# Layer-0 table sums moved to accumulating DMAs into `acc`, and per-batch centring of layers 1 to 3 replaced by a centred W1

A Trainium2 kernel in raw Bass, reviewed for correctness before it was run.

## The reference

~~~python
import numpy as np
import jax
import jax.numpy as jnp
def _softmax(x, axis=-1):
    return jax.nn.softmax(x, axis=axis)
def _gelu(x):
    return jax.nn.gelu(x, approximate=True)
def _silu(x):
    return jax.nn.silu(x)
def _sigmoid(x):
    return jax.nn.sigmoid(x)
def _layernorm(x, axis=-1, eps=1e-05):
    m = jnp.mean(x, axis=axis, keepdims=True)
    v = jnp.var(x, axis=axis, keepdims=True)
    return (x - m) / jnp.sqrt(v + eps)
def _scatter_add(tgt, idx, src, axis=0):
    return tgt.at[idx].add(src)
def _segment_sum(src, seg, n):
    return jax.ops.segment_sum(src, seg, n)
kernel_name = 'mk_gnn_resnorm_d4_gnn_r16_92e58b'
def setup_inputs(seed: int=0):
    np.random.seed(seed)
    _w = jnp.asarray
    def _rec_inputs():
        import jax
        import jax.numpy as jnp
        _gk = jax.random.key(seed)
        x = 0.0002542 + 0.9999 * jax.random.normal(jax.random.fold_in(_gk, 1), (12500, 64), jnp.float32)
        src = jax.random.randint(jax.random.fold_in(_gk, 2), (400000,), 0, 12500, jnp.int32)
        dst = jnp.minimum((12500 * jax.random.uniform(jax.random.fold_in(_gk, 3), (400000,)) ** 2.0).astype(jnp.int32), 199999)
        _o = jnp.argsort(dst, stable=True)
        src = src[_o]
        dst = dst[_o]
        edge_type_2 = jax.random.randint(jax.random.fold_in(_gk, 13), (400000,), 0, 2, jnp.int32)
        edge_weight = jax.random.uniform(jax.random.fold_in(_gk, 14), (400000,), jnp.float32, 0.0, 0.999999)
        edge_weight_n2 = jax.random.uniform(jax.random.fold_in(_gk, 15), (400000,), jnp.float32, 0.0, 0.999999)
        return (x, src, dst, edge_type_2, edge_weight, edge_weight_n2)
    x, src, dst, edge_type_2, edge_weight, edge_weight_n2 = _rec_inputs()
    def _L0_gnn_setup():
        import jax, jax.numpy as jnp
        import numpy as np
        N_ENTITIES = 12500
        N_RELATIONS = 2
        EMBED_DIM = 64
        N_EDGES = 125000
        key = jax.random.key(seed)
        k1, k2, k3, k4, k5, k6, k7, k8 = jax.random.split(key, 8)
        edge_index = jax.random.randint(k1, (2, N_EDGES), 0, N_ENTITIES, dtype=jnp.int32)
        edge_type = jax.random.randint(k2, (N_EDGES,), 0, N_RELATIONS, dtype=jnp.int32)
        entity_emb = jax.random.normal(k3, (N_ENTITIES, EMBED_DIM), dtype=jnp.float32)
        relation_emb = jax.random.normal(k4, (N_RELATIONS, EMBED_DIM), dtype=jnp.float32)
        att_w = jax.random.normal(k5, (2 * EMBED_DIM, 1), dtype=jnp.float32) * 0.08
        att_b = jax.random.normal(k6, (1,), dtype=jnp.float32) * 0.08
        W_w = jax.random.normal(k7, (EMBED_DIM, EMBED_DIM), dtype=jnp.float32) * 0.12
        W_b = jax.random.normal(k8, (EMBED_DIM,), dtype=jnp.float32) * 0.12
        return {'edge_index': edge_index, 'edge_type': edge_type, 'entity_emb': entity_emb, 'relation_emb': relation_emb, 'att_w': att_w, 'att_b': att_b, 'W_w': W_w, 'W_b': W_b}
    _L0_gnn_all = _L0_gnn_setup()
    _L0_gnn_in = {k: v for k, v in _L0_gnn_all.items() if k in ('relation_emb', 'att_w', 'att_b', 'W_w', 'W_b')}
    del _L0_gnn_all
    def _L1_gnn_setup():
        import jax, jax.numpy as jnp
        import numpy as np
        N_NODES = 6250
        N_EDGES = 100000
        IN_FEATS = 64
        OUT_FEATS = 64
        key = jax.random.key(seed)
        k_x, k_src, k_dst, k_w = jax.random.split(key, 4)
        x = jax.random.normal(k_x, (N_NODES, IN_FEATS), dtype=jnp.float32)
        src = jax.random.randint(k_src, (N_EDGES,), 0, N_NODES, dtype=jnp.int64)
        dst = jax.random.randint(k_dst, (N_EDGES,), 0, N_NODES, dtype=jnp.int64)
        bound = 1.0 / np.sqrt(IN_FEATS)
        W = jax.random.uniform(k_w, (OUT_FEATS, IN_FEATS), dtype=jnp.float32, minval=-bound, maxval=bound)
        b = jnp.zeros((OUT_FEATS,), dtype=jnp.float32)
        return {'x': x, 'src': src, 'dst': dst, 'W': W, 'b': b}
    _L1_gnn_all = _L1_gnn_setup()
    _L1_gnn_in = {k: v for k, v in _L1_gnn_all.items() if k in ('W', 'b')}
    del _L1_gnn_all
    def _L2_gnn_setup():
        import jax, jax.numpy as jnp
        import numpy as np
        N_NODES = 3125
        N_EDGES = 100000
        N_FEAT = 64
        key = jax.random.key(seed)
        k1, k2, k3 = jax.random.split(key, 3)
        x = jax.random.normal(k1, (N_NODES, N_FEAT), dtype=jnp.float32)
        edge_index = jax.random.randint(k2, (2, N_EDGES), 0, N_NODES, dtype=jnp.int64)
        edge_weights = jax.random.uniform(k3, (N_EDGES,), dtype=jnp.float32)
        return {'x': x, 'edge_index': edge_index, 'edge_weights': edge_weights}
    _L2_gnn_all = _L2_gnn_setup()
    _L2_gnn_in = {k: v for k, v in _L2_gnn_all.items() if k in ()}
    del _L2_gnn_all
    def _L3_gnn_setup():
        import jax, jax.numpy as jnp
        import numpy as np
        N_NODES = 6250
        N_EDGES = 100000
        D_FEAT = 64
        key = jax.random.key(seed)
        k1, k2, k3, k4 = jax.random.split(key, 4)
        inputs = jax.random.normal(k1, (N_NODES, D_FEAT), dtype=jnp.float32)
        eidx = jax.random.randint(k2, (2, N_EDGES), 0, N_NODES, dtype=jnp.int32)
        enorm = jax.random.uniform(k3, (N_EDGES,), dtype=jnp.float32)
        esgn = jax.random.normal(k4, (N_EDGES,), dtype=jnp.float32)
        return {'inputs': inputs, 'eidx': eidx, 'enorm': enorm, 'esgn': esgn}
    _L3_gnn_all = _L3_gnn_setup()
    _L3_gnn_in = {k: v for k, v in _L3_gnn_all.items() if k in ()}
    del _L3_gnn_all
    return {'x': x, 'src': src, 'dst': dst, 'edge_type_2': edge_type_2, 'edge_weight': edge_weight, 'edge_weight_n2': edge_weight_n2, 'L0_gnn_relation_emb': _L0_gnn_in['relation_emb'], 'L0_gnn_att_w': _L0_gnn_in['att_w'], 'L0_gnn_att_b': _L0_gnn_in['att_b'], 'L0_gnn_W_w': _L0_gnn_in['W_w'], 'L0_gnn_W_b': _L0_gnn_in['W_b'], 'L1_gnn_W': _L1_gnn_in['W'], 'L1_gnn_b': _L1_gnn_in['b']}
def reference(x, src, dst, edge_type_2, edge_weight, edge_weight_n2, L0_gnn_relation_emb, L0_gnn_att_w, L0_gnn_att_b, L0_gnn_W_w, L0_gnn_W_b, L1_gnn_W, L1_gnn_b):
    import jax
    import jax.numpy as jnp
    def _L0_gnn_ref(edge_index, edge_type, entity_emb, relation_emb, att_w, att_b, W_w, W_b):
        import jax, jax.numpy as jnp
        import numpy as np
        N_ENTITIES = 12500
        N_RELATIONS = 2
        EMBED_DIM = 64
        N_EDGES = 125000
        head = entity_emb[edge_index[0]]
        tail = entity_emb[edge_index[1]]
        rel = relation_emb[edge_type]
        head_rel = jnp.concatenate([head, rel], axis=-1)
        att_scores = jax.nn.sigmoid(head_rel @ att_w + att_b)
        neighbor_emb = att_scores * tail
        aggr_emb = jax.ops.segment_sum(neighbor_emb, edge_index[0], num_segments=N_ENTITIES)
        return jnp.tanh(aggr_emb @ W_w.T + W_b)
    def _L1_gnn_ref(x, src, dst, W, b):
        import jax, jax.numpy as jnp
        import numpy as np
        N_NODES = 6250
        N_EDGES = 100000
        IN_FEATS = 64
        OUT_FEATS = 64
        n = x.shape[0]
        agg = jax.ops.segment_sum(x[src], dst, num_segments=n)
        deg = jax.ops.segment_sum(jnp.ones(src.shape, x.dtype), dst, num_segments=n)
        h = jnp.where(deg[:, None] > 0, agg, x)
        return h @ W.T + b
    def _L2_gnn_ref(x, edge_index, edge_weights):
        import jax, jax.numpy as jnp
        import numpy as np
        N_NODES = 3125
        N_EDGES = 100000
        N_FEAT = 64
        src = edge_index[0]
        tgt = edge_index[1]
        messages = x[src] * edge_weights[:, None]
        out = jax.ops.segment_sum(messages, tgt, num_segments=x.shape[0])
        return out
    def _L3_gnn_ref(inputs, eidx, enorm, esgn):
        import jax, jax.numpy as jnp
        import numpy as np
        N_NODES = 6250
        N_EDGES = 100000
        D_FEAT = 64
        sidx, tidx = (eidx[0], eidx[1])
        message = inputs[sidx] * (esgn * enorm)[:, None]
        res = jax.ops.segment_sum(message, tidx, num_segments=inputs.shape[0])
        return res
    edge_index = jnp.stack([src, dst])
    x = _layernorm(x + _L0_gnn_ref(edge_index, edge_type_2, x, L0_gnn_relation_emb, L0_gnn_att_w, L0_gnn_att_b, L0_gnn_W_w, L0_gnn_W_b), axis=-1)
    x = _layernorm(x + _L1_gnn_ref(x, src, dst, L1_gnn_W, L1_gnn_b), axis=-1)
    x = _layernorm(x + _L2_gnn_ref(x, edge_index, edge_weight), axis=-1)
    x = _layernorm(x + _L3_gnn_ref(x, edge_index, edge_weight, edge_weight_n2), axis=-1)
    return x
_drawn_inputs = setup_inputs
def setup_inputs(seed=0):
    import zlib
    import numpy as np
    out = dict(_drawn_inputs(seed))
    spreads = {'L1_gnn_b': (0.0, 0.1)}
    factors = {}
    for name, (base, spread) in spreads.items():
        noise = np.random.default_rng([zlib.crc32(name.encode()), seed]).standard_normal(out[name].shape)
        drawn = base * np.exp(spread * noise) if base else spread * noise
        out[name] = jnp.asarray(drawn.astype(out[name].dtype))
    for name, factor in factors.items():
        out[name] = (out[name] * factor).astype(out[name].dtype)
    return out
~~~

## The kernel before

This version passed the check below.

Parts that the change does not touch are left out, as marked.

~~~python
import concourse.bass as bass
from concourse import mybir
from concourse.alu_op_type import AluOpType as ALU
from contextlib import ExitStack
F32, I32, I16, BF16 = mybir.dt.float32, mybir.dt.int32, mybir.dt.int16, mybir.dt.bfloat16
ACT = mybir.ActivationFunctionType
AX = mybir.AxisListType
ds = bass.ds
P = 128
N, F, E = 12500, 64, 400000
C = E // P
GC = 5
NG = C // GC
Q = 125
CQ = C // Q
HQ = CQ // GC
GE = GC * P
T = (N + P - 1) // P
NP = T * P
LAST = N - (T - 1) * P
BT_ = 7
NB = T // BT_
BN = BT_ * P
KEYS = 2 * NP
ROWS = KEYS + P
EPS = 1e-5
NTAB = 3
XW = F + 1
CD = 1350
NT = (C - CD) // GC
G0 = CD // GC
D = 5
DT = D * T
WD = 64
WC = 94
FAR = 65536.0
NOWHERE = 1048576.0
R = 6
OHR = 3
BR = 10
PSD = 4
FZ = 14
# ... lines 43 to 45 left out
MSGS = 2
IDXS = 4
PARTS = [(0, 200, (5,), 4), (200, 300, (3, 2), 4), (300, 500, (2, 2, 1), 4), (500, 700, (1, 1, 1, 1, 1), 3),
         (700, 1050, (1, 1, 1, 1, 1), 4), (1050, CD, (1, 1, 1, 1, 1), D)]
BLOCKS = [(g + sum(parts[:i]), k) for a, b, parts, _ in PARTS for g in range(a, b, GC) for i, k in enumerate(parts)]
NBLK = len(BLOCKS)
BLOCK_OF = [b for b, (_, k) in enumerate(BLOCKS) for _ in range(k)]
def rows_of(c):
    return next((d for _, b, _, d in PARTS if c < b), WD)
ROWS_OF = [rows_of(c) for c, _ in BLOCKS]
# ... lines 56 to 64 left out
SEGS, SEG_OF = segments(NBLK, WC, 4)
NSEG = len(SEGS) - 1
SEGS0, SEG_OF0 = segments(NB0, WD, 6)
NS0 = len(SEGS0) - 1
def slots(seg_of, block_cost, zone_cost, zones_per, slots_n, first):
    blocks_n, segs_n = len(seg_of), seg_of[-1] + 1
    per = (sum(block_cost) + segs_n * zones_per * zone_cost) / (slots_n - 6 - first)
# ... lines 72 to 113 left out
BLOCK_END, ZONE_END = trailing_slots(
    [max(0.17 * k * d, 0.12 * k * d + 0.14 * d + 0.2) for (_, k), d in zip(BLOCKS, ROWS_OF)], 1.5)
QD, QT = 170, 45
NQD, NQT = -(-CD // QD), -(-NT // QT)
# ... lines 118 to 120 left out
NU = -(-T // 4)
# ... lines 122 to 129 left out
NCB = CD - C0
XB_AT = [min(n for n in range(NT0) if BLOCK0_END[n + 1] > SEGS0[s_]) for s_ in range(NS0)]
def landed(n):
    return [16 * (1 + len(range(k, n, NTAB))) for k in range(NTAB)]
def xw_loads(n):
    return 16 * sum(GC if G00 + m < G0 else 1 for m in range(n % 2, n + 1, 2))
SLICES = [(0, 28), (28, 56), (56, 84), (84, T)]
ACC_CLEARS = [(0, 8), (8, 12), (12, NB)]
def acc_cleared(l):
    return NB - 1 + len(ACC_CLEARS) * l
ZONES = [(z * T // FZ, (z + 1) * T // FZ) for z in range(FZ)]
def program(nc, x, src, dst, edge_type_2, edge_weight, edge_weight_n2, rel, att_w, att_b, W0, b0, W1, b1, out):
    ctx = ExitStack()
    with ctx:
        def sb(name, shape, dt=F32):
            return ctx.enter_context(nc.sbuf_tensor(name, shape, dt))
        def sem(name):
            return ctx.enter_context(nc.semaphore(name))
        tables = [nc.dram_tensor(f"table{k}", (ROWS, F), F32, kind="Internal").ap() for k in range(NTAB)]
        xt = [nc.dram_tensor(f"xt{l}", (NP, F), F32, kind="Internal").ap() for l in range(3)]
        key_rows = nc.dram_tensor("key_rows", (NG, GE), I16, kind="Internal").ap()
        cmin_d = nc.dram_tensor("cmin_d", (1, C), I32, kind="Internal").ap()
        base_d = nc.dram_tensor("base_d", (1, C), F32, kind="Internal").ap()
        bad_d = nc.dram_tensor("bad_d", (E,), F32, kind="Internal").ap()
        nbad_d = nc.dram_tensor("nbad_d", (1, 4 * NG), I32, kind="Internal").ap()
        nq_d = nc.dram_tensor("nq_d", (1, Q), F32, kind="Internal").ap()
        src_d, dst_d = (nc.dram_tensor(f"{n}_d", (P, C), F32, kind="Internal").ap() for n in ("src", "dst"))
        deg_d = nc.dram_tensor("deg_d", (1, NP), F32, kind="Internal").ap()
        w_d = nc.dram_tensor("w_d", (2, P, C), F32, kind="Internal").ap()
        AR = 11700
# ... lines 160 to 186 left out
        GW = GC * XW
        gbuf = arena[:, 0:R * GW]
        OW = GC * WD
# ... lines 190 to 217 left out
        lower = sb("lower", [P, P], BF16)
        trash_i = sb("trash_i", [P, 1], I32)
        trash_f = sb("trash_f", [P, 1])
        w_in = sb("w_in", [F, 2 * F])
        w0T = sb("w0T", [F + 1, F])
        w1T = sb("w1T", [F + 1, F])
        attw = sb("attw", [P, 2 * F])
        relb = sb("relb", [P, 2 * F])
        attb = sb("attb", [P, 1])
        relc = sb("relc", [P, 2])
        att = sb("att", [P, 2 * T])
        alone, no_deg = att[:, 0:T], att[:, T:2 * T]
        zatt = sb("zatt", [P, T])
# ... lines 231 to 246 left out
        rows0 = 3125 + 3 * ND
        segb0, boff0 = (arena[0:1, rows0 + k * ND0:rows0 + k * ND0 + NB0] for k in range(2))
        gmin = arena[0:1, rows0 + 2 * ND0:rows0 + 2 * ND0 + NT]
        rows1 = rows0 + 2 * ND0 + NTT
        sbase, sbase0 = arena[0:1, rows1:rows1 + NSEG], arena[0:1, rows1 + 64:rows1 + 64 + NS0]
        nq_row = stat[0:1, 0:Q]
        STAGED = AR + 2 * CQ * P + 2 * NTAB * BN
        offs_i, offs0_i, cols_i, bases_i, bases0_i, cbase_i = (
            dinfo[:, sum(m[:k]):sum(m[:k + 1])] for m in [(ND, ND0, NTT, 64, 32, padded(NCB))] for k in range(6))
        si = y[:, 0:CD].bitcast(I32)
        badr = r_src
        kd = dst_l[:, 0:CD]
        nslo = src_i[:, 0:CD].bitcast(F32)
        nkt = key_f[:, 0:C0]
        DENSE_AT = 9730
        dense = [mem[:, DENSE_AT + p * WC * T:DENSE_AT + (p + 1) * WC * T] for p in range(2)]
        LISTS_AT = DENSE_AT + 2 * WC * T
        kd_q, nslo_q, wd_q, src_q, dst_q, wt_q = ([mem[:, at + p * n:at + (p + 1) * n] for p in range(2)] for n, at in (
            [(QD, LISTS_AT + 2 * k * QD) for k in range(3)] + [(QT * GC, LISTS_AT + 6 * QD + 2 * k * QT * GC) for k in range(3)]))
        assert LISTS_AT + 6 * (QD + QT * GC) <= AR + 2 * CQ * P + 4 * C
        win = big[:, 0:2 * WD * T]
        stage = [big[:, 2 * CQ * P + p * NTAB * BN:2 * CQ * P + (p + 1) * NTAB * BN] for p in range(2)]
        ps = ctx.enter_context(nc.psum_tensor("ps", [P, 4096], F32))
        BK = 512
        ps_bt = ps[0:WD, 0:GE]
        ps_m = ps[:, 2 * BK:2 * BK + GC * F]
        ps_pair = [ps[:, (3 + 2 * p) * BK:(5 + 2 * p) * BK] for p in range(2)]
        ps_tr0 = [ps[:, (3 + p) * BK:(4 + p) * BK] for p in range(2)]
# ... lines 275 to 283 left out
        ps_dg = ps[:, 6 * BK:6 * BK + T]
        const_done, ld_dst, ld_st, ld_w, ld_c, ld_x, xpad = (sem(n) for n in (
            "const_done", "ld_dst", "ld_st", "ld_w", "ld_c", "ld_x", "xpad"))
        key16_done, keyrow_w, list_done, tr_done, dch, zeros_done = (sem(n) for n in (
            "key16_done", "keyrow_w", "list_done", "tr_done", "dch", "zeros_done"))
        ev = [sem("ev_dve"), sem("ev_act")]
        wt_ps, wt_done = sem("wt_ps"), sem("wt_done")
        keyb_in = [sem(f"keyb_in{p}") for p in range(2)]
        xw_in = [sem(f"xw_in{p}") for p in range(2)]
        xb_in = [sem(f"xb_in{p}") for p in range(2)]
        same_done, bt_done, bts_done, m_done, msg_done, idx_done, rep_done = (sem(n) for n in (
            "same_done", "bt_done", "bts_done", "m_done", "msg_done", "idx_done", "rep_done"))
        scat = [sem(f"scat{k}") for k in range(NTAB)]
# ... lines 297 to 299 left out
            "at_ps", "at_done", "s_sum", "s_add", "win_cleared", "codes_done", "xb_zero"))
        w_saved, keys_done, lists_saved, dense_zero = (sem(n) for n in (
            "w_saved", "keys_done", "lists_saved", "dense_zero"))
        dl_in, tl_in = ([sem(f"{n}{p}") for p in range(2)] for n in ("dl_in", "tl_in"))
        z_done, zt_ps = ([sem(f"{n}{l}") for l in range(2)] for n in ("z_done", "zt_ps"))
        zt_sb, b_done, own_add, deg_ps = (sem(n) for n in ("zt_sb", "b_done", "own_add", "deg_ps"))
        tab_sum, th_done, y_done = sem("tab_sum"), sem("th_done"), sem("y_done")
        tb_in = [sem(f"tb_in{p}") for p in range(2)]
        cmin_done, row_w, row_l, base_done, rows_done = (sem(n) for n in (
            "cmin_done", "row_w", "row_l", "base_done", "rows_done"))
        bad_done, bad_w, nb_done, nq_w, nq_l, tot_done = (sem(n) for n in (
            "bad_done", "bad_w", "nb_done", "nq_w", "nq_l", "tot_done"))
        passed = sem("passed")
# ... lines 313 to 358 left out
            return a.rearrange("p (q t) -> p t q", t=CQ)
        lists = [(r_src, src_i), (r_key, key_f), (r_w, w1_c), (r_w2, w12_c), (r_dst, dst_l)]
        batches = [(a, t, min(4, CQ - t)) for a in range(5) for t in range(0, CQ, 4)]
        per_list = len(batches) // 5
        def ps_tr(b):
            return ps[:, (b % 4) * BK:(b % 4) * BK + 4 * Q].rearrange("p (t q) -> p t q", q=Q)
        def evacuated(b):
            return [(b + 1) // 2, b // 2]
        def evacuate(eng, copy, which, b0, b1):
            for b in range(b0, b1):
                if b % 2 == which:
                    a, t, n = batches[b]
                    eng.wait_ge(tr_done, b + 1)
# ... lines 372 to 374 left out
        def _(sp):
            def rows(a):
                return a.rearrange("(q e) -> q e", q=Q)
            def load_list(to, a, done):
                for lo, hi in ((0, 112), (112, Q)):
                    sp.dma_start(to[lo:hi, :], rows(a)[lo:hi, :]).then_inc(done, 16)
            load_list(r_dst.bitcast(I32), dst, ld_dst)
            load_list(r_src.bitcast(I32), src, ld_st)
# ... lines 383 to 401 left out
            for n in range(NT0):
# ... lines 403 to 406 left out
                sp.dma_start(keyb[:, n % 2 * GE:(n % 2 + 1) * GE],
                             key_rows[g:g + 1, :].to_broadcast([P, GE])).then_inc(keyb_in[n % 2], 16)
                if n >= 2:
                    sp.wait_ge(m_done, n - 1)
# ... lines 411 to 433 left out
                for s_ in range(NS0):
                    if n == XB_AT[s_]:
                        if s_ >= 2:
                            sp.wait_ge(s_sum, NU * (s_ - 1))
                        at = bases.value(s_)
                        for t in range(2):
# ... lines 440 to 444 left out
            with sp.If(fix.total() > 0):
                for k in range(NTAB):
                    sp.wait_ge(scat[k], landed(NT0 * GC)[k])
                sp.wait_ge(f0_free, 1)
                sp.dma_start(badg, nbad_d).then_inc(f0_row, 16)
                sp.wait_ge(f0_row, 16)
                sp.reg_mov(fix.n, 0)
                with sp.Fori(0, NG) as g:
                    with sp.If(fix.group(g) > 0):
                        with sp.Fori(0, GC) as k:
# ... lines 455 to 460 left out
                            sp.dma_start(fkcol, krow.rearrange("o p -> p o")).then_inc(f0_ld, 16)
                            sp.dma_start(fkey, krow.to_broadcast([P, P])).then_inc(f0_ld, 16)
                            wait_alone(sp, f0_s, sp.snap(n * 16, min_val=16, max_val=16 * 3 * C))
                    sp.sem_inc(passed, 1)
            sp.sem_inc(passed, 1)
            for k in range(NTAB):
                sp.wait_ge(scat[k], landed(NT0 * GC)[k])
            sp.wait_ge(s_add, NU * NS0)
            sp.wait_ge(cleared0, NS0 * NU)
            def store(l, s_):
                lo, hi = SLICES[s_]
                sp.wait_ge(x_new, len(SLICES) * l + s_ + 1)
                whole = min(hi, T - 1) if l == 3 else hi
                to = out if l == 3 else xt[l]
                sp.dma_start(to[lo * P:whole * P, :].rearrange("(j p) f -> p j f", p=P),
                             x3[:, lo:whole, 0:F]).then_inc(x_out, 16)
            for b in range(NB):
                if b >= 2:
                    sp.wait_ge(sum_done, b - 1)
                for k in range(NTAB):
                    sp.dma_start(stage[b % 2][:, k * BN:(k + 1) * BN].rearrange("p (j f) -> p j f", f=2 * F),
                                 tables[k][b * 2 * BN:(b + 1) * 2 * BN, :].rearrange("(j p two) f -> p j (two f)", p=P, two=2)
                                 ).then_inc(tb_in[b % 2], 16)
                if b == 11:
                    store(0, 0)
            def load_dense(l, q):
                a, z = q * QD, min((q + 1) * QD, CD)
                sp.dma_start(kd_q[q % 2][:, 0:z - a], dst_d[:, a:z]).then_inc(dl_in[q % 2], 16)
                sp.dma_start(nslo_q[q % 2][:, 0:z - a], src_d[:, a:z]).then_inc(dl_in[q % 2], 16)
# ... lines 490 to 531 left out
            for l in range(4):
                if 0 < l < 3:
                    sp.wait_ge(main_end, l)
                    if l == 1:
                        sp.dma_start(deg_d, acc[F:F + 1, 0:NP]).then_inc(row_w, 16)
                        sp.wait_ge(row_w, 48)
                        sp.dma_start(degs, deg_d.rearrange("o (t p) -> (o t) p", p=P)).then_inc(row_l, 16)
# ... lines 539 to 544 left out
            sp.dma_start(out[(T - 1) * P:N, :], x3[0:LAST, T - 1, 0:F]).then_inc(x_out, 16)
            sp.wait_ge(x_out, (4 * len(SLICES) + 1) * 16)
        @block.gpsimd
        def _(pool):
# ... lines 549 to 564 left out
            for k in range(NTAB):
                pool.dma_start(tables[k].rearrange("r f -> (r f)").rearrange("(p a b) -> p a b", p=P, a=16),
                               zeros.unsqueeze(1).to_broadcast([P, 16, ROWS * F // P // 16])).then_inc(scat[k], 16)
            for n in range(NT0):
                pool.wait_ge(msg_done, n + 1)
                pool.wait_ge(idx_done, n + 1)
                for k in range(GC):
                    i = n * GC + k
                    pool.wait_ge(scat[i % NTAB], landed(i)[i % NTAB])
                    pool.indirect_dma_start(
                        out=tables[i % NTAB][:, :],
                        out_offset=bass.IndirectOffsetOnAxis(ap=idx[:, i % (IDXS * GC):i % (IDXS * GC) + 1], axis=0),
                        in_=msg[:, i % (MSGS * GC) * F:(i % (MSGS * GC) + 1) * F], in_offset=None,
                        compute_op=ALU.add).then_inc(scat[i % NTAB], 16)
            fix = Fix(pool, "pool_f")
            pool.wait_ge(tot_done, 1)
            with pool.If(fix.total() > 0):
                pool.wait_ge(f0_row, 16)
                pool.wait_ge(scat[0], landed(NT0 * GC)[0])
                pool.reg_mov(fix.n, 0)
                with pool.Fori(0, NG) as g:
# ... lines 586 to 609 left out
                                    in_offset=bass.IndirectOffsetOnAxis(ap=fcol[:, 0:1], axis=0)).then_inc(fix_g, 16)
                        pool.sem_inc(passed, 1)
                pool.sem_inc(passed, 1)
            pool.wait_ge(lists_saved, 32)
            def clear_acc(lo, hi):
                pool.memset(acc[0:F + 1, lo * BN:hi * BN], 0.0).then_inc(acc_zero, 1)
            for b in range(NB):
                first, second, third = (stage[b % 2][:, k * BN:(k + 1) * BN] for k in range(NTAB))
                pool.wait_ge(tb_in[b % 2], (b // 2 + 1) * (16 * NTAB))
                pool.tensor_tensor(first, first, second, ALU.add).then_inc(tab_sum, 1)
                pool.wait_ge(tab_sum, 2 * b + 1)
                pool.tensor_tensor(first, first, third, ALU.add).then_inc(tab_sum, 1)
                if b == 0:
                    pool.memset(mem[:, DENSE_AT:AR], 0.0).then_inc(dense_zero, 1)
                if b == 1:
                    pool.memset(mem[:, STAGED:LISTS_AT], 0.0).then_inc(dense_zero, 1)
                if b >= 2:
                    pool.wait_ge(sum_done, b - 1)
                    clear_acc(b - 2, b - 1)
            pool.wait_ge(sum_done, NB)
            clear_acc(NB - 2, NB)
            pool.memset(mem[:, AR + T * F:STAGED], 0.0).then_inc(dense_zero, 1)
            for l in range(3):
                if l:
                    for lo, hi in ACC_CLEARS:
                        pool.wait_ge(o_done[l - 1], hi)
                        clear_acc(lo, hi)
                pool.wait_ge(x_out, (l + 1) * len(SLICES) * 16)
                for n in range(NT):
                    if n >= R:
# ... lines 640 to 651 left out
        def _(act):
            act.dma_start(w_in[:, 0:F], W0[:, :]).then_inc(ld_c, 16)
            act.dma_start(w_in[:, F:2 * F], W1[:, :]).then_inc(ld_c, 16)
            act.dma_start(w0T[F:F + 1, :], b0.rearrange("(o f) -> o f", o=1)).then_inc(ld_c, 16)
            act.dma_start(w1T[F:F + 1, :], b1.rearrange("(o f) -> o f", o=1)).then_inc(ld_c, 16)
            act.dma_start(attw[:, :], att_w.rearrange("f o -> (f o)").partition_broadcast(P)).then_inc(ld_c, 16)
            act.dma_start(relb[:, :], rel.rearrange("t f -> (t f)").partition_broadcast(P)).then_inc(ld_c, 16)
            act.dma_start(attb[:, :], att_b.partition_broadcast(P)).then_inc(ld_c, 16)
            act.wait_ge(xpad, 1)
            act.dma_start(x3[:, 0:T - 1, 0:F],
# ... lines 662 to 665 left out
            def codes(i):
# ... lines 667 to 675 left out
                act.activation(at, at, ACT.Relu, bias=1.0, scale=-1.0).then_inc(lo0_done, 1)
            def codes_up_to(i, added):
                while i < C0 // GC and (i < BR // GC or BLOCK_OF[(i - BR // GC) * GC + GC - 1] < added):
                    codes(i)
# ... lines 680 to 687 left out
            def clear0(u):
                i = u % NU * 4
                at = win[:, i * P:min(i + 4, T) * P]
                act.copy(at, zero_c[:, :].to_broadcast([P, at.shape[1]])).then_inc(cleared0, 1)
            code = 0
            for n in range(NT0):
# ... lines 694 to 701 left out
                if n == 2:
                    act.wait_ge(codes_done, 1)
                    for k in range(NTAB):
                        act.wait_ge(scat[k], 16)
                if n >= 2:
                    code = codes_up_to(code, BLOCK0_END[n + 1])
                act.wait_ge(m_done, n + 1)
                if n >= MSGS:
                    for k in range(NTAB):
                        act.wait_ge(scat[k], landed((n - MSGS + 1) * GC)[k])
                o = n % MSGS * GC * F
                act.copy(msg[:, o:o + GC * F], ps_m).then_inc(msg_done, 1)
# ... lines 714 to 722 left out
            def tanh(b):
                act.wait_ge(b_done, b + 1)
                if b >= 2:
                    act.wait_ge(y_done, b - 1)
                act.activation(hb[b % 2], ps_B[b % 2], ACT.Tanh).then_inc(th_done, 1)
            def square(k, b):
                act.wait_ge(cen_done, k * NB + b + 1)
                if b >= 2:
                    act.wait_ge(var_done, k * NB + b - 1)
                act.activation(squares[k][b % 2], y[:, b * BT_ * F:(b + 1) * BT_ * F], ACT.Square).then_inc(sq_done, 1)
            def roots(k, b):
                for lo, hi in SLICES:
                    if b == hi // BT_ - 1:
# ... lines 736 to 746 left out
            def clear(zi, l):
                lo, hi = ZONES[zi % FZ]
                act.wait_ge(flush_done[l], zi + 1)
                act.copy(dense[zi // FZ % 2][:, lo * WC:hi * WC],
                         zero_c[:, :].to_broadcast([P, (hi - lo) * WC])).then_inc(cleared[l], 1)
            for l in range(3):
                weight = l > 0
# ... lines 754 to 794 left out
        def _(pe):
            pe.wait_ge(const_done, 4)
            for b, (a, t, n) in enumerate(batches):
# ... lines 798 to 806 left out
                last.then_inc(tr_done, 1)
            pe.wait_ge(ld_c, 7 * 16)
            for k in range(2):
                last = pe.transpose(ps_wt[:, k * F:(k + 1) * F], w_in[:, k * F:(k + 1) * F], ident[0:F, 0:F])
            last.then_inc(wt_ps, 1)
            pe.wait_ge(ev[0], evacuated(len(batches))[0])
            pe.wait_ge(ev[1], evacuated(len(batches))[1])
            pe.wait_ge(wt_done, 2)
            def block_sums0(b):
                c, parts = BLOCKS[b]
# ... lines 817 to 821 left out
                if s_:
                    pe.wait_ge(s_add, NU * s_)
                w = ROWS_OF[b] * T
                for k in range(parts):
# ... lines 826 to 841 left out
            def key_sums(u):
# ... lines 843 to 846 left out
                if u >= 2:
                    pe.wait_ge(s_add, u - 1)
                for k in range(min(4, T - 4 * i)):
                    last = pe.matmul(ps_s[u % 2][:, k * P:(k + 1) * P], at_sb[u % 2][:, k * P:(k + 1) * P], xb[s_ % 2],
# ... lines 851 to 897 left out
            def times_w0(b):
                pe.wait_ge(zt_sb, b + 1)
                if b >= 2:
                    pe.wait_ge(th_done, b - 1)
                for k in range(BT_):
                    last = pe.matmul(ps_B[b % 2][:, k * F:(k + 1) * F], zT[b % 2][:, k * P:(k + 1) * P], w0T[:, :],
# ... lines 904 to 926 left out
            for l in range(3):
                M = F + 1 if l == 0 else F
# ... lines 929 to 974 left out
                def sums_out(b, l=l):
                    if b >= 2:
                        pe.wait_ge(o_used[l], b - 1)
                    for k in range(BT_):
                        at = acc[0:F, (b * BT_ + k) * P:(b * BT_ + k + 1) * P]
# ... lines 980 to 988 left out
                def times_w1(b, l=l):
                    pe.wait_ge(own_add, b + 1)
                    if b >= 2:
                        pe.wait_ge(o_used[l], b - 1)
                    for k in range(BT_):
                        t = b * BT_ + k
                        last = pe.matmul(ps_O[b % 2][:, k * F:(k + 1) * F], acc[0:F + 1, t * P:(t + 1) * P], w1T[:, :],
                                         start=True, stop=True)
                    last.then_inc(o_done[l], 1)
                if l == 0:
                    pe.wait_ge(row_l, 48)
                    pe.transpose(ps_dg, degs, ident[0:T, 0:T]).then_inc(deg_ps, 1)
                    for b in range(NB + 1):
                        if b < NB:
                            turn_own(b)
                        if b:
                            times_w1(b - 1)
# ... lines 1006 to 1009 left out
        def _(dve):
# ... lines 1011 to 1018 left out
            d1 = r_dst.bitcast(I32).rearrange("q (t e) -> q t e", t=CQ)
            v.tensor_reduce(cmin[:, :], d1, AX.X, ALU.min).then_inc(cmin_done, 1)
            v.wait_ge(ld_st, 64)
            link(v.scalar_tensor_tensor(r_key, r_src.bitcast(I32), 2.0, r_key.bitcast(I32), ALU.mult, ALU.add))
# ... lines 1023 to 1096 left out
            v.sem_inc(list_done, 1)
            v.tensor_tensor(r_w2, r_w, r_w2, ALU.mult).then_inc(list_done, 1)
            v.wait_ge(row_l, 32)
            v.tensor_tensor(r_dst.rearrange("q (t e) -> q t e", t=CQ), d1, bc(base_q[:, :], CQ, P),
                            ALU.subtract).then_inc(list_done, 1)
            evacuate(v, v.tensor_copy, 0, 2 * per_list, len(batches))
            v.wait_ge(wt_ps, 1)
            v.tensor_copy(w0T[0:F, :], ps_wt[:, 0:F]).then_inc(wt_done, 1)
            v.tensor_copy(w1T[0:F, :], ps_wt[:, F:2 * F]).then_inc(wt_done, 1)
            v.wait_ge(ev[0], evacuated(len(batches))[0])
            v.wait_ge(ev[1], evacuated(len(batches))[1])
            def keys0(n):
                v.wait_ge(keyb_in[n % 2], (n // 2 + 1) * 16)
# ... lines 1110 to 1176 left out
            def block_hots0(b):
# ... lines 1178 to 1185 left out
                ins.then_inc(blk0_done, 1)
            def hots0_up_to(b, added):
                while b < NB0 and (BLOCKS[b][0] + BLOCKS[b][1] <= BR or
                                   BLOCK_OF[BLOCKS[b][0] + BLOCKS[b][1] - 1 - BR] < added):
# ... lines 1190 to 1194 left out
            def block_add0(b):
                s_ = SEG_OF0[b]
                if b == SEGS0[s_]:
                    v.wait_ge(cleared0, s_ * NU)
                rows = ROWS_OF[b]
                at = win_t[:, :, :, ds(offs0.value(b), rows)]
# ... lines 1201 to 1205 left out
            def key_add(u):
# ... lines 1207 to 1212 left out
                if s_:
                    v.wait_ge(s_add, u - NU + 1)
                v.wait_ge(s_sum, u + 1)
                if s_ == 0:
                    v.tensor_copy(at, ps_s[u % 2][:, 0:w]).then_inc(s_add, 1)
                else:
                    v.tensor_tensor(at, at, ps_s[u % 2][:, 0:w], ALU.add).then_inc(s_add, 1)
            yv = y[:, 0:T * F].rearrange("p (j f) -> p j f", f=F)
            xv = x3[:, :, 0:F]
            keys0(0)
            hot = 0
            for n in range(NT0):
# ... lines 1225 to 1254 left out
                for b in range(BLOCK0_END[n], BLOCK0_END[n + 1]):
                    block_add0(b)
                    hot = hots0_up_to(hot, b + 1)
            v.wait_ge(msg_done, NT0)
            v.sem_inc(f0_free, 1)
            fix = Fix(v, "dve_f")
# ... lines 1261 to 1283 left out
                    v.sem_inc(passed, 1)
            v.sem_inc(passed, 1)
            v.wait_ge(att_c, 2)
            for p in range(2):
                link(v.memset(zT[p][F:F + 1, :], 1.0))
            def table_sum(b):
                v.wait_ge(tab_sum, 2 * (b + 1))
                if b:
                    v.wait_ge(z_done[0], b)
                v.tensor_tensor(tsum, stage[b % 2][:, 0:BN], acc[:, b * BN:(b + 1) * BN], ALU.add).then_inc(sum_done, 1)
                v.wait_ge(sum_done, b + 1)
                t4 = tsum.rearrange("p (j t f) -> p j t f", t=2, f=F)
                a4 = att.rearrange("p (t j) -> p j t", t=2)[:, b * BT_:(b + 1) * BT_, :]
                v.tensor_tensor(t4, t4, a4.unsqueeze(3).to_broadcast([P, BT_, 2, F]), ALU.mult).then_inc(e0x, 1)
                v.wait_ge(e0x, b + 1)
                if b >= 2:
# ... lines 1300 to 1302 left out
            def tanh_plus_x(b):
                v.wait_ge(th_done, b + 1)
                v.tensor_tensor(yv[:, b * BT_:(b + 1) * BT_, :], hb[b % 2].rearrange("p (j f) -> p j f", f=F),
                                xv[:, b * BT_:(b + 1) * BT_, :], ALU.add).then_inc(y_done, 1)
                v.wait_ge(y_done, b + 1)
            mean, var, rstd = (stat[:, i * T:(i + 1) * T] for i in range(3))
            def centre(k, b):
                t = slice(b * BT_, (b + 1) * BT_)
                link(v.tensor_reduce(mean[:, t], yv[:, t, :], AX.X, ALU.add))
                v.scalar_tensor_tensor(yv[:, t, :], bc(mean[:, t], BT_, F), -1.0 / F, yv[:, t, :], ALU.mult,
                                       ALU.add).then_inc(cen_done, 1)
            def spread(k, b):
                v.wait_ge(sq_done, k * NB + b + 1)
                v.tensor_reduce(var[:, b * BT_:(b + 1) * BT_], squares[k][b % 2].rearrange("p (j f) -> p j f", f=F),
                                AX.X, ALU.add).then_inc(var_done, 1)
            def scales(k, b):
                for i, (lo, hi) in enumerate(SLICES):
                    if b == hi // BT_ - 1:
                        v.wait_ge(sd_done, k * len(SLICES) + i + 1)
                        link(v.reciprocal(rstd[:, lo:hi], var[:, lo:hi]))
                        v.tensor_tensor(xv[:, lo:hi, :], yv[:, lo:hi, :], bc(rstd[:, lo:hi], hi - lo, F),
                                        ALU.mult).then_inc(x_new, 1)
            for step in range(NB + 4):
                if step < NB:
                    table_sum(step)
                if 0 <= step - 2 < NB:
                    tanh_plus_x(step - 2)
                    centre(0, step - 2)
                if 0 <= step - 3 < NB:
                    spread(0, step - 3)
                scales(0, step - 4)
            dense_s = [d.rearrange("p (s d) -> p s d", s=T) for d in dense]
            offs = Row(v, "dve_o", offs_i, WC - D)
            cols = Row(v, "dve_c", cols_i, N - WD)
            bases = Row(v, "dve_s", bases_i, N - WC)
            v.reg_mov(fix.n, 0)
            def fixup(l, M):
                with v.If(fix.total() > 0):
# ... lines 1341 to 1343 left out
                    with v.Fori(0, NG) as g:
                        with v.If(fix.group(g) > 0):
                            with v.Fori(0, GC) as k:
# ... lines 1347 to 1353 left out
                                with v.Fori(0, T) as j:
# ... lines 1355 to 1358 left out
                                    else:
                                        v.tensor_scalar(fix_oh, iota_f[:, 0:P], fdst[:, 0:1],
                                                        fw[:, 0:1], ALU.is_equal,
                                                        ALU.mult).then_inc(fix_one, 1)
                                    v.drain()
                                    v.tensor_scalar(fdst[:, :], fdst[:, :], float(P), None, ALU.subtract)
# ... lines 1365 to 1370 left out
                v.sem_inc(passed, 1)
            for l in range(3):
                M = F + 1 if l == 0 else F
                blk_l = blk.bitcast(BF16) if l == 0 else blk
                v.wait_ge(x_new, (l + 1) * len(SLICES))
                if l == 0:
                    link(v.memset(gbuf.rearrange("p (k f) -> p k f", f=XW)[:, :, F:XW], 1.0))
                    v.wait_ge(dense_zero, 3)
                link(v.memset(y[:, 0:T * F], 0.0))
                def tail_oh(n):
                    q = (n % OHR) * OW
                    return ohr[:, q:q + OW].rearrange("p (k d) -> p k d", k=GC)
                def tail_hots(n, l=l):
# ... lines 1384 to 1388 left out
                    v.tensor_tensor(tail_oh(n), iota_p[:, 0:WD].unsqueeze(1).to_broadcast([P, GC, WD]),
                                    bc(dst_q[q % 2][:, c:c + GC], GC, WD),
                                    ALU.is_equal).then_inc(oh_plain if l else oh_done[l], 1)
                def tail_weights(n, l=l):
                    if l == 0:
# ... lines 1394 to 1396 left out
                    v.tensor_tensor(tail_oh(n), tail_oh(n), bc(wt_q[q % 2][:, c:c + GC], GC, WD),
                                    ALU.mult).then_inc(oh_done[l], 1)
                def block_hots(b, l=l, blk_l=blk_l):
                    c, parts = BLOCKS[b]
# ... lines 1401 to 1411 left out
                def block_add(b, l=l):
# ... lines 1413 to 1421 left out
                    v.tensor_tensor(at, at, new, ALU.add).then_inc(d_add[l], 1)
                def flush_add(s_, added, l=l, M=M):
                    at = acc[0:M, ds(bases.value(s_), WC)]
                    v.wait_ge(acc_add[l], added)
                    v.wait_ge(flush_done[l], (s_ + 1) * FZ)
                    v.tensor_tensor(at, at, ps_f[0:M, :], ALU.add).then_inc(f_add[l], 1)
                def tail_add(n, flushed, l=l, M=M):
# ... lines 1429 to 1434 left out
                    v.tensor_tensor(at, at, ps_w[n % 2][0:M, :], ALU.add).then_inc(acc_add[l], 1)
                def hots_up_to(b, added):
                    while b < NBLK and (BLOCKS[b][0] + BLOCKS[b][1] <= BR or
                                        BLOCK_OF[BLOCKS[b][0] + BLOCKS[b][1] - 1 - BR] < added):
# ... lines 1439 to 1470 left out
                def batch(a, b):
                    return a[:, b * BT_:(b + 1) * BT_, :]
                def plus_x(b, l=l):
                    v.wait_ge(o_done[l], b + 1)
                    v.tensor_tensor(batch(yv, b), ps_O[b % 2].rearrange("p (j f) -> p j f", f=F), batch(xv, b),
                                    ALU.add).then_inc(o_used[l], 1)
                    v.wait_ge(o_used[l], b + 1)
                def own_rows(b):
                    if b >= 2:
                        v.wait_ge(zt_ps[1], b - 1)
                    o3 = own[b % 2].rearrange("p (j f) -> p j f", f=XW)
                    t = slice(b * BT_, (b + 1) * BT_)
                    v.tensor_copy(o3[:, :, F], no_deg[:, t])
                    v.tensor_tensor(o3[:, :, 0:F], batch(xv, b), bc(alone[:, t], BT_, F), ALU.mult).then_inc(z_done[1], 1)
                def add_own(b):
                    v.wait_ge(zt_ps[1], b + 1)
                    at = acc[0:F + 1, b * BN:(b + 1) * BN]
                    v.tensor_tensor(at, at, ps_T[b % 2], ALU.add).then_inc(own_add, 1)
                if l == 0:
# ... lines 1490 to 1492 left out
                    for step in range(NB + 4):
                        if step < NB:
                            own_rows(step)
                        if 0 <= step - 1 < NB:
                            add_own(step - 1)
                        if 0 <= step - 2 < NB:
                            plus_x(step - 2)
                            centre(1, step - 2)
                        if 0 <= step - 3 < NB:
                            spread(1, step - 3)
                        scales(1, step - 4)
                else:
                    for step in range(NB + 2):
                        if step < NB:
                            plus_x(step)
                            centre(l + 1, step)
                        if 0 <= step - 1 < NB:
                            spread(l + 1, step - 1)
                        scales(l + 1, step - 2)
_INS = ["x", "src", "dst", "edge_type_2", "edge_weight", "edge_weight_n2", "L0_gnn_relation_emb", "L0_gnn_att_w",
        "L0_gnn_att_b", "L0_gnn_W_w", "L0_gnn_W_b", "L1_gnn_W", "L1_gnn_b"]
def kernel(**inputs):
# ... lines 1515 to 1520 left out
    for name in _INS:
        a = _np.ascontiguousarray(inputs[name])
        arrays[f"in_{name}_dram"] = a
        args.append(nc.dram_tensor(f"in_{name}_dram", a.shape, _mybir.dt.from_np(a.dtype), kind="ExternalInput").ap())
    args.append(nc.dram_tensor("out_0_dram", (N, F), F32, kind="ExternalOutput").ap())
# ... lines 1526 to 1529 left out
~~~

## The change

The three scatter tables of layer 0 used to be staged in SBUF and added by GpSimd. Now only table 0 is staged, while tables 1 and 2 are added straight into `acc` by accumulating DMAs from the GpSimd queue, pipelined two batches deep, and the vector engine does one final add. Layer-normalised rows already have zero mean, so the explicit centring after layers 1 to 3 is dropped. For layer 1 the weight and bias rows of `w1T` are centred once instead, which leaves the output rows centred.

~~~diff
--- before.py
+++ after.py
@@ -135,9 +135,9 @@
     return 16 * sum(GC if G00 + m < G0 else 1 for m in range(n % 2, n + 1, 2))
 SLICES = [(0, 28), (28, 56), (56, 84), (84, T)]
 ACC_CLEARS = [(0, 8), (8, 12), (12, NB)]
 def acc_cleared(l):
-    return NB - 1 + len(ACC_CLEARS) * l
+    return NB + len(ACC_CLEARS) * l
 ZONES = [(z * T // FZ, (z + 1) * T // FZ) for z in range(FZ)]
 def program(nc, x, src, dst, edge_type_2, edge_weight, edge_weight_n2, rel, att_w, att_b, W0, b0, W1, b1, out):
     ctx = ExitStack()
     with ctx:
@@ -220,8 +220,9 @@
         trash_f = sb("trash_f", [P, 1])
         w_in = sb("w_in", [F, 2 * F])
         w0T = sb("w0T", [F + 1, F])
         w1T = sb("w1T", [F + 1, F])
+        w1_mean = sb("w1_mean", [F + 1, 1])
         attw = sb("attw", [P, 2 * F])
         relb = sb("relb", [P, 2 * F])
         attb = sb("attb", [P, 1])
         relc = sb("relc", [P, 2])
@@ -249,9 +250,9 @@
         gmin = arena[0:1, rows0 + 2 * ND0:rows0 + 2 * ND0 + NT]
         rows1 = rows0 + 2 * ND0 + NTT
         sbase, sbase0 = arena[0:1, rows1:rows1 + NSEG], arena[0:1, rows1 + 64:rows1 + 64 + NS0]
         nq_row = stat[0:1, 0:Q]
-        STAGED = AR + 2 * CQ * P + 2 * NTAB * BN
+        STAGED = AR + 2 * CQ * P + 2 * BN
         offs_i, offs0_i, cols_i, bases_i, bases0_i, cbase_i = (
             dinfo[:, sum(m[:k]):sum(m[:k + 1])] for m in [(ND, ND0, NTT, 64, 32, padded(NCB))] for k in range(6))
         si = y[:, 0:CD].bitcast(I32)
         badr = r_src
@@ -264,9 +265,9 @@
         kd_q, nslo_q, wd_q, src_q, dst_q, wt_q = ([mem[:, at + p * n:at + (p + 1) * n] for p in range(2)] for n, at in (
             [(QD, LISTS_AT + 2 * k * QD) for k in range(3)] + [(QT * GC, LISTS_AT + 6 * QD + 2 * k * QT * GC) for k in range(3)]))
         assert LISTS_AT + 6 * (QD + QT * GC) <= AR + 2 * CQ * P + 4 * C
         win = big[:, 0:2 * WD * T]
-        stage = [big[:, 2 * CQ * P + p * NTAB * BN:2 * CQ * P + (p + 1) * NTAB * BN] for p in range(2)]
+        stage = [big[:, 2 * CQ * P + p * BN:2 * CQ * P + (p + 1) * BN] for p in range(2)]
         ps = ctx.enter_context(nc.psum_tensor("ps", [P, 4096], F32))
         BK = 512
         ps_bt = ps[0:WD, 0:GE]
         ps_m = ps[:, 2 * BK:2 * BK + GC * F]
@@ -286,9 +287,9 @@
             "const_done", "ld_dst", "ld_st", "ld_w", "ld_c", "ld_x", "xpad"))
         key16_done, keyrow_w, list_done, tr_done, dch, zeros_done = (sem(n) for n in (
             "key16_done", "keyrow_w", "list_done", "tr_done", "dch", "zeros_done"))
         ev = [sem("ev_dve"), sem("ev_act")]
-        wt_ps, wt_done = sem("wt_ps"), sem("wt_done")
+        wt_ps, wt_done, w1_centred = sem("wt_ps"), sem("wt_done"), sem("w1_centred")
         keyb_in = [sem(f"keyb_in{p}") for p in range(2)]
         xw_in = [sem(f"xw_in{p}") for p in range(2)]
         xb_in = [sem(f"xb_in{p}") for p in range(2)]
         same_done, bt_done, bts_done, m_done, msg_done, idx_done, rep_done = (sem(n) for n in (
@@ -302,9 +303,9 @@
             "w_saved", "keys_done", "lists_saved", "dense_zero"))
         dl_in, tl_in = ([sem(f"{n}{p}") for p in range(2)] for n in ("dl_in", "tl_in"))
         z_done, zt_ps = ([sem(f"{n}{l}") for l in range(2)] for n in ("z_done", "zt_ps"))
         zt_sb, b_done, own_add, deg_ps = (sem(n) for n in ("zt_sb", "b_done", "own_add", "deg_ps"))
-        tab_sum, th_done, y_done = sem("tab_sum"), sem("th_done"), sem("y_done")
+        tab_odd, th_done, y_done = sem("tab_odd"), sem("th_done"), sem("y_done")
         tb_in = [sem(f"tb_in{p}") for p in range(2)]
         cmin_done, row_w, row_l, base_done, rows_done = (sem(n) for n in (
             "cmin_done", "row_w", "row_l", "base_done", "rows_done"))
         bad_done, bad_w, nb_done, nq_w, nq_l, tot_done = (sem(n) for n in (
@@ -361,8 +362,14 @@
         batches = [(a, t, min(4, CQ - t)) for a in range(5) for t in range(0, CQ, 4)]
         per_list = len(batches) // 5
         def ps_tr(b):
             return ps[:, (b % 4) * BK:(b % 4) * BK + 4 * Q].rearrange("p (t q) -> p t q", q=Q)
+        def table_rows(k, b):
+            return tables[k][b * 2 * BN:(b + 1) * 2 * BN, :].rearrange("(j p two) f -> p j (two f)", p=P, two=2)
+        second_in = [(scat[p], landed(NT0 * GC)[p]) for p in range(2)]
+        third_in = [(scat[2], landed(NT0 * GC)[2]), (tab_odd, 0)]
+        def added(b):
+            return 16 * (b // 2 + 1)
         def evacuated(b):
             return [(b + 1) // 2, b // 2]
         def evacuate(eng, copy, which, b0, b1):
             for b in range(b0, b1):
@@ -476,12 +483,9 @@
                              x3[:, lo:whole, 0:F]).then_inc(x_out, 16)
             for b in range(NB):
                 if b >= 2:
                     sp.wait_ge(sum_done, b - 1)
-                for k in range(NTAB):
-                    sp.dma_start(stage[b % 2][:, k * BN:(k + 1) * BN].rearrange("p (j f) -> p j f", f=2 * F),
-                                 tables[k][b * 2 * BN:(b + 1) * 2 * BN, :].rearrange("(j p two) f -> p j (two f)", p=P, two=2)
-                                 ).then_inc(tb_in[b % 2], 16)
+                sp.dma_start(stage[b % 2].rearrange("p (j f) -> p j f", f=2 * F), table_rows(0, b)).then_inc(tb_in[b % 2], 16)
                 if b == 11:
                     store(0, 0)
             def load_dense(l, q):
                 a, z = q * QD, min((q + 1) * QD, CD)
@@ -612,23 +616,35 @@
                 pool.sem_inc(passed, 1)
             pool.wait_ge(lists_saved, 32)
             def clear_acc(lo, hi):
                 pool.memset(acc[0:F + 1, lo * BN:hi * BN], 0.0).then_inc(acc_zero, 1)
-            for b in range(NB):
-                first, second, third = (stage[b % 2][:, k * BN:(k + 1) * BN] for k in range(NTAB))
-                pool.wait_ge(tb_in[b % 2], (b // 2 + 1) * (16 * NTAB))
-                pool.tensor_tensor(first, first, second, ALU.add).then_inc(tab_sum, 1)
-                pool.wait_ge(tab_sum, 2 * b + 1)
-                pool.tensor_tensor(first, first, third, ALU.add).then_inc(tab_sum, 1)
-                if b == 0:
+            for k in range(NTAB):
+                pool.wait_ge(scat[k], landed(NT0 * GC)[k])
+            pool.wait_ge(s_add, NU * NS0)
+            def add_table(k, b, done):
+                pool.dma_start(acc[:, b * BN:(b + 1) * BN].rearrange("p (j f) -> p j f", f=2 * F), table_rows(k, b),
+                               accum_op=ALU.add).then_inc(done[0], 16)
+            for step in range(NB + 4):
+                b = step - 2
+                if 0 <= b < NB:
+                    done = second_in[b % 2]
+                    pool.wait_ge(done[0], done[1] + added(b))
+                    if b >= 2:
+                        done = third_in[b % 2]
+                        pool.wait_ge(done[0], done[1] + added(b - 2))
+                    add_table(2, b, third_in[b % 2])
+                if step < NB:
+                    add_table(1, step, second_in[step % 2])
+                if step == 2:
                     pool.memset(mem[:, DENSE_AT:AR], 0.0).then_inc(dense_zero, 1)
-                if b == 1:
+                if step == 3:
                     pool.memset(mem[:, STAGED:LISTS_AT], 0.0).then_inc(dense_zero, 1)
-                if b >= 2:
-                    pool.wait_ge(sum_done, b - 1)
-                    clear_acc(b - 2, b - 1)
+                if 0 <= step - 5 < NB - 2:
+                    pool.wait_ge(sum_done, step - 4)
+                    clear_acc(step - 5, step - 4)
             pool.wait_ge(sum_done, NB)
-            clear_acc(NB - 2, NB)
+            for b in range(NB - 2, NB):
+                clear_acc(b, b + 1)
             pool.memset(mem[:, AR + T * F:STAGED], 0.0).then_inc(dense_zero, 1)
             for l in range(3):
                 if l:
                     for lo, hi in ACC_CLEARS:
@@ -725,9 +741,12 @@
                 if b >= 2:
                     act.wait_ge(y_done, b - 1)
                 act.activation(hb[b % 2], ps_B[b % 2], ACT.Tanh).then_inc(th_done, 1)
             def square(k, b):
-                act.wait_ge(cen_done, k * NB + b + 1)
+                if k:
+                    act.wait_ge(o_used[k - 1], b + 1)
+                else:
+                    act.wait_ge(cen_done, b + 1)
                 if b >= 2:
                     act.wait_ge(var_done, k * NB + b - 1)
                 act.activation(squares[k][b % 2], y[:, b * BT_ * F:(b + 1) * BT_ * F], ACT.Square).then_inc(sq_done, 1)
             def roots(k, b):
@@ -995,8 +1014,9 @@
                         last = pe.matmul(ps_O[b % 2][:, k * F:(k + 1) * F], acc[0:F + 1, t * P:(t + 1) * P], w1T[:, :],
                                          start=True, stop=True)
                     last.then_inc(o_done[l], 1)
                 if l == 0:
+                    pe.wait_ge(w1_centred, 1)
                     pe.wait_ge(row_l, 48)
                     pe.transpose(ps_dg, degs, ident[0:T, 0:T]).then_inc(deg_ps, 1)
                     for b in range(NB + 1):
                         if b < NB:
@@ -1286,12 +1306,14 @@
             v.wait_ge(att_c, 2)
             for p in range(2):
                 link(v.memset(zT[p][F:F + 1, :], 1.0))
             def table_sum(b):
-                v.wait_ge(tab_sum, 2 * (b + 1))
+                v.wait_ge(tb_in[b % 2], added(b))
+                done = third_in[b % 2]
+                v.wait_ge(done[0], done[1] + added(b))
                 if b:
                     v.wait_ge(z_done[0], b)
-                v.tensor_tensor(tsum, stage[b % 2][:, 0:BN], acc[:, b * BN:(b + 1) * BN], ALU.add).then_inc(sum_done, 1)
+                v.tensor_tensor(tsum, stage[b % 2], acc[:, b * BN:(b + 1) * BN], ALU.add).then_inc(sum_done, 1)
                 v.wait_ge(sum_done, b + 1)
                 t4 = tsum.rearrange("p (j t f) -> p j t f", t=2, f=F)
                 a4 = att.rearrange("p (t j) -> p j t", t=2)[:, b * BT_:(b + 1) * BT_, :]
                 v.tensor_tensor(t4, t4, a4.unsqueeze(3).to_broadcast([P, BT_, 2, F]), ALU.mult).then_inc(e0x, 1)
@@ -1305,9 +1327,9 @@
                 v.tensor_tensor(yv[:, b * BT_:(b + 1) * BT_, :], hb[b % 2].rearrange("p (j f) -> p j f", f=F),
                                 xv[:, b * BT_:(b + 1) * BT_, :], ALU.add).then_inc(y_done, 1)
                 v.wait_ge(y_done, b + 1)
             mean, var, rstd = (stat[:, i * T:(i + 1) * T] for i in range(3))
-            def centre(k, b):
+            def centre(b):
                 t = slice(b * BT_, (b + 1) * BT_)
                 link(v.tensor_reduce(mean[:, t], yv[:, t, :], AX.X, ALU.add))
                 v.scalar_tensor_tensor(yv[:, t, :], bc(mean[:, t], BT_, F), -1.0 / F, yv[:, t, :], ALU.mult,
                                        ALU.add).then_inc(cen_done, 1)
@@ -1326,9 +1348,9 @@
                 if step < NB:
                     table_sum(step)
                 if 0 <= step - 2 < NB:
                     tanh_plus_x(step - 2)
-                    centre(0, step - 2)
+                    centre(step - 2)
                 if 0 <= step - 3 < NB:
                     spread(0, step - 3)
                 scales(0, step - 4)
             dense_s = [d.rearrange("p (s d) -> p s d", s=T) for d in dense]
@@ -1373,8 +1395,12 @@
                 M = F + 1 if l == 0 else F
                 blk_l = blk.bitcast(BF16) if l == 0 else blk
                 v.wait_ge(x_new, (l + 1) * len(SLICES))
                 if l == 0:
+                    v.wait_ge(ld_c, 7 * 16)
+                    link(v.tensor_reduce(w1_mean[:, :], w1T[:, :], AX.X, ALU.add))
+                    v.scalar_tensor_tensor(w1T[:, :], w1_mean[:, 0:1].to_broadcast([F + 1, F]), -1.0 / F, w1T[:, :],
+                                           ALU.mult, ALU.add).then_inc(w1_centred, 1)
                     link(v.memset(gbuf.rearrange("p (k f) -> p k f", f=XW)[:, :, F:XW], 1.0))
                     v.wait_ge(dense_zero, 3)
                 link(v.memset(y[:, 0:T * F], 0.0))
                 def tail_oh(n):
@@ -1473,9 +1499,8 @@
                 def plus_x(b, l=l):
                     v.wait_ge(o_done[l], b + 1)
                     v.tensor_tensor(batch(yv, b), ps_O[b % 2].rearrange("p (j f) -> p j f", f=F), batch(xv, b),
                                     ALU.add).then_inc(o_used[l], 1)
-                    v.wait_ge(o_used[l], b + 1)
                 def own_rows(b):
                     if b >= 2:
                         v.wait_ge(zt_ps[1], b - 1)
                     o3 = own[b % 2].rearrange("p (j f) -> p j f", f=XW)
@@ -1496,17 +1521,15 @@
                         if 0 <= step - 1 < NB:
                             add_own(step - 1)
                         if 0 <= step - 2 < NB:
                             plus_x(step - 2)
-                            centre(1, step - 2)
                         if 0 <= step - 3 < NB:
                             spread(1, step - 3)
                         scales(1, step - 4)
                 else:
                     for step in range(NB + 2):
                         if step < NB:
                             plus_x(step)
-                            centre(l + 1, step)
                         if 0 <= step - 1 < NB:
                             spread(l + 1, step - 1)
                         scales(l + 1, step - 2)
 _INS = ["x", "src", "dst", "edge_type_2", "edge_weight", "edge_weight_n2", "L0_gnn_relation_emb", "L0_gnn_att_w",
~~~

## The check

The check is the build for the chip, then a run in the instruction-level simulator with its race detector on. The run must end, and the outputs must be finite and agree with the reference within bounds. The ways it can end:

A. it passes
B. a data race: two accesses to the same memory (SBUF, PSUM or DRAM) that nothing orders, a PSUM bank conflict among them
C. a semaphore race: a wait that different increments can meet, or an increment or clear that is not ordered with a wait and can change what the wait sees
D. deadlock or hang: instructions wait on each other for ever, whether the build finds the cycle, the simulator stops, or the run times out
E. NaN or inf turns up in an output or on the way
F. wrong values: finite, but they differ from the reference by more than the check allows
G. a read of memory that was never written or still holds another tile's data, or an access out of bounds
H. the build refuses the kernel: no space, an operand or instruction that the hardware rules do not allow, or a check of the builder such as low-precision accumulation
I. the chip stops the program with an error

## The review, before the run

**Accumulating DMAs into `acc`.** The window sums in `acc` are written by DVE in `key_add`. GpSimd now waits `s_add` at `NU * NS0` and every `scat[k]` at `landed(NT0 * GC)[k]`, so both `acc` and the tables are complete before `add_table`. Both sides have the same `[128, 7, 128]` shape, and the table view is the old staged layout. For each batch, table 2 is issued only after table 1 has landed (`pool.wait_ge(done[0], done[1] + added(b))`). This is needed because an accumulating DMA reads its destination first and writes it later. Other batches touch disjoint columns.

**Shared semaphores.** `second_in` reuses `scat[0]` and `scat[1]`; `third_in` uses `scat[2]` and `tab_odd`.
- Step s waits for batch s-2 of table 1 before issuing batch s on the same semaphore.
- The table 2 DMA for batch b waits for batch b-2 first.
- One DMA is therefore in flight per semaphore, and `16 * (b // 2 + 1)` is exact.
- Older waits on `scat` are `>=` at values reached before the reuse starts.

**`table_sum`.** DVE waits `tb_in` and `third_in` for b, then reads `stage` and `acc`. SP reloads `stage[b % 2]` after `sum_done >= b-1`, which means sum b-2 is done. `tb_in` receives one DMA per batch, matching `added(b)`.

**Clears.** Steps 5 to 16 clear batches 0 to 11 after `sum_done >= step - 4`. Two single clears follow, so `acc_zero` reaches 14 = NB and `acc_cleared` agrees. `dense_zero` still receives 3 increments.

**Deadlock.** At step s GpSimd needs the sum of s-5, whose last table was issued at step s-3. SP's `store(0, 0)` at b = 11 needs DVE step 7. Neither closes a cycle.

**Regions.** `STAGED` is now 11700 + 6400 + 1792 = 19892, exactly the end of `stage[1]`. The zeroed ranges 9730–11700, 17972–19892 and 19892–28154, with DVE's memset of `y` at 11700–17972, cover both dense buffers.

**Least trusted place.** The memset of `mem[:, STAGED:LISTS_AT]` overlaps `win`, which ends at 24244. ACT's `clear0` also writes there. GpSimd used to reach this memset through `tb_in`, hence through SP's `sp.wait_ge(cleared0, NS0 * NU)`. It now has no wait on `cleared0`, and `s_add` alone does not cover the final `clear0`, which follows the evacuation that feeds it.
- What remains is `pool.wait_ge(msg_done, n + 1)` up to NT0.
- ACT runs in order, so a `clear0` issued before its last message copy is covered.
- The slot planner spreads the work over `slots_n - 6 - first` slots, and DVE has no key additions after its loop, so the last zone should fall several trips before NT0.
- The calling lines are not shown, so this closes by inference.

DVE's writes of `y` over `win` remain ordered, because `tb_in` still follows SP's `cleared0` wait.

**Centred W1.** `w1T[k, o]` is reduced over o, bias row included, after `ld_c` reaches 7*16, and seven DMAs signal it. The copies into rows 0 to 63 are ordered through PE's `wt_done` wait. PE waits `w1_centred` before `times_w1`. `w1_mean` is linked before use.

**Dropped centring.** Layer 0 still centres. The layer 1 output and residual both have zero mean. Layers 2 and 3 are weighted sums of zero-mean rows, so the mean stays at rounding level and the sum of squares is still the variance. The bias multiplier row holds the degree plus `no_deg`; both are unchanged.

**Semaphores of the norm.** `square(k, b)` waits `o_used[k - 1] >= b + 1`, incremented once per `plus_x`. The removed DVE wait on `o_used` is replaced for `scales` by the chain `o_used`, `sq_done`, `var_done`, `sd_done`. `cen_done` now reaches only NB, and its visible waiter uses b + 1 for k = 0.

**Build.** Accumulation is issued from GpSimd, the DMA path that the Trainium skill's DMA page requires for it. One `[65, 1]` tensor and one net semaphore are added. The new helper `added` is shadowed only by parameters in the lines shown.

Chances: A 74%, B 12%, C 2%, D 3%, E 1%, F 3%, G 1%, H 3%, I 1%.

Forecast: A

## The result

The version passed the check. It also gave the right result on a Trainium2 chip.

## Why

No run with a part left out is shown, so the lines have to carry the argument. The check and the chip run agree with them.

**Two accumulations into the same columns.** For each batch, tables 1 and 2 and then the vector engine all use `acc[:, b * BN:(b + 1) * BN]`. Table 1 is issued at step b. Table 2 is issued at step b + 2, after `pool.wait_ge(done[0], done[1] + added(b))` on the semaphore of the first. `table_sum` then waits for the semaphore of the second. The Trainium skill's page "DMA: Bandwidth & Descriptors" says that an accumulating DMA reads its destination and writes it later, with nothing holding the bytes between. Without the wait, one of the two additions could be lost.

**The start of the accumulation.** The earlier values in `acc` come from the vector engine. `pool.wait_ge(s_add, NU * NS0)` stands before the first `add_table`. The three waits on `scat[k]` at `landed(NT0 * GC)[k]` mean that the scatters have landed in the tables.

**Reused semaphores.** Those same waits make it safe to count on from `landed(NT0 * GC)` in `second_in` and `third_in`. The old value is reached before any new increment can start.
- At step s, table 1 of batch s-2 has been waited for before batch s is issued on the same semaphore.
- For table 2, batch b waits for batch b-2.
- So 16 per DMA and `16 * (b // 2 + 1)` are exact. With two DMAs in flight on one semaphore, part of the later one could fill the count of the earlier one.

**The clears.** Steps 5 to 16 clear batches 0 to 11 singly, and the last loop clears 12 and 13. That is 14 increments of `acc_zero`, and `acc_cleared` now begins at `NB`, which is 14. With the old `NB - 1`, the wait for layer index 1 could pass at 16, before the last clear of that layer.

**The stage and the zeroed ranges.** `STAGED` is 11700 + 6400 + 1792 = 19892, the end of `stage[1]` if `big` begins at `AR`. The memset at step 3 starts there while stage loads are still running. The range from 17972 up to it is cleared only after `sum_done` reaches `NB`. A `STAGED` smaller by one `BN` would have let the early memset write over `stage[1]`.

**The lost path through `cleared0`.** GpSimd no longer waits for `tb_in`, so it no longer inherits SP's `sp.wait_ge(cleared0, NS0 * NU)`. The step 3 memset covers part of `win`, which `clear0` also writes. In the lines shown, what remains is the `s_add` wait, the earlier `pool.wait_ge(msg_done, n + 1)` loop and the order of the ScalarE queue. The pass, with the race detector on, indicates that some order exists for the schedule built here. The calls to `clear0` are left out, so which line gives that order is not settled.

**The norms.** `reference` adds `h @ W.T + b` to rows that a layer norm has left with mean near zero. Centring `w1T[:, :]` over its outputs covers all 65 rows, bias included, so the output mean vanishes, up to rounding, for any input row. Had only the first 64 rows been centred, the mean of the bias would have stayed in the rows. Layers 2 and 3 are weighted sums of zero-mean rows, so they need no change. `pe.wait_ge(w1_centred, 1)` stands before the first `times_w1`.

**The removed `o_used` wait.** `spread` waits for `sq_done`, which ScalarE raises only after waiting for `o_used[k - 1]`. `scales` comes later still, after `sd_done`, so its read of `yv` is ordered by this longer chain.

The size of the residual mean was not printed. Whether these inputs took the `fix.total() > 0` branch is not shown either.

## On a chip

The chip result was right, so nothing is left open for that run; runs with other inputs or timings are not shown. The Trainium skill's DMA page reports lost additions on silicon when accumulates on the same bytes overlap, and here the code's waits prevent that overlap.

## The review in hindsight

The forecast was right. The deciding steps were the count "One DMA is therefore in flight per semaphore", worked out for both table streams, and the observation that table 2 waits for table 1 of the same batch. The clear count of 14 against the new `acc_cleared` closed another place where an off-by-one would matter.

The review also found an ordering path that the change silently removed, from `tb_in` through `cleared0`, and said openly that it closed by inference. The result agrees with that inference but does not prove the argument about the slot planner.

There is one real gap. The memset of `mem[:, DENSE_AT:AR]` at step 2 lost the same path through `tb_in`. The review counted it among the zeroed ranges but did not ask who used 9730 to 11700 before.

## What to carry to other kernels

When a wait is replaced, list everything that the old wait ordered indirectly, and check each later read and write of that engine against what remains. When accumulating DMAs share a destination, each must wait for the full completion of the one before. When a semaphore is reused, check that its old total is reached before the first new increment, and, where a wait counts on an earlier DMA alone, that no later DMA on it is issued before the earlier one has been waited for. When a centring step is dropped, check that every term added to the row has zero mean, bias included.
